# A change to a kernel

A Trainium2 kernel in raw Bass. Each change is traced through the code before it is run; then its result is given, and at the end why.

## The inputs

From the reference program:

~~~python
kernel_name = 'mk_seq_preln_d1_jaxref_r8_8a84ef'
~~~

The reference program's inputs, by name, type and shape:

~~~text
L0_attn_x: float32 [8, 512, 128]
L0_attn_W_qkv: float32 [384, 128]
L0_attn_b_qkv: float32 [384]
L0_attn_W_proj: float32 [128, 128]
L0_attn_b_proj: float32 [128]
L0_ffn_Wg: float32 [128, 8]
L0_ffn_alpha: float32 [8]
L0_ffn_ln_w: float32 [8, 128]
L0_ffn_ln_b: float32 [8, 128]
L0_ffn_fc1_w: float32 [8, 128, 512]
L0_ffn_fc1_b: float32 [8, 512]
L0_ffn_fc2_w: float32 [8, 512, 128]
L0_ffn_fc2_b: float32 [8, 128]
~~~

## The kernel

This version passes the check below. Parts that the changes do not touch are left out, as marked.

~~~python
import math
from contextlib import ExitStack
import numpy as np
import concourse.bass as bass
from concourse import mybir
F32, BF16, U32, I32 = mybir.dt.float32, mybir.dt.bfloat16, mybir.dt.uint32, mybir.dt.int32
ALU = mybir.AluOpType
ACT = mybir.ActivationFunctionType
AX = mybir.AxisListType
P = 128
EPS = 1e-5
NEG = -3.0e38
PARTS = 3
PART_STEP = (0, 2, 3)
STACKED = ((0, 0, 0, 1, 1, 2), (0, 1, 2, 0, 1, 0))
PRODUCTS = len(STACKED[0])
MAX_ROW = P - PARTS
K1, K2 = MAX_ROW, MAX_ROW + PARTS
HPG = 4
BANKFUL = ((4, 1), (3, 1), (2, 2), (1, 4))
UNIT = tuple((blocks, tuple(range(h, h + n))) for blocks, n in BANKFUL for h in range(0, HPG, n))
UNITS = len(UNIT)
ROW_END = tuple(max(u for u in range(UNITS) if UNIT[u][0] == blocks) for blocks in (4, 3, 2, 1))
PV_ORDER = tuple(sorted(range(len(ROW_END)), key=lambda row: ROW_END[row]))
LAG = 24
PV_LAG = 7
FRONT = {"ln_stats": 1, "ln_agg": 3, "xnT": 8, "q": 10, "k": 13, "v": 30}
APPLY = (6, 6, 6, 6)
SPLIT = ((11, 12, 13, 15), (14, 15, 16, 18))
SECOND_HALF = 23
GROUP = {"max_parts": 11, "maxT": 17}
BACK = {"residual": 25, "o_load": 43, "o_invert": 50, "o_spread": 57, "o_scale": 61,
        "proj": 64}
ROUTE = (("r_stats1", 100), ("r_agg1", 103), ("r_xf", 107), ("r_stats2", 108), ("xfT", 109),
         ("r_agg2", 112), ("gate", 114), ("r_z", 116), ("r_top", 118), ("r_exp", 119), ("r_copy", 119),
         ("r_comb", 122), ("rank", 124))
DISPATCH = 127
SLOTS = 6
P_RING = 12
CAP = 4096
TILE = 256
REGION = CAP + TILE
ROW = 132
ID, GATE = 128, 129
EARLY, EARLY_BATCHES = 17, 6
TILES = 39
Z_RING, W_RING, Y_RING = 6, 4, 3
AUX = 8
AHEAD = 3
def build(nc, x, wqT, wkT, wvT, bq, bk, bv, wpT, bp, wg, alpha, wpack, out):
    B, T, C = x.shape
    E = wg.shape[1]
    F = 4 * C
    D = 8
    H = C // D
    NT = T // P
    NG = H // HPG
    G = B * NG
    NK = F // P
    SCALE = float(D) ** -0.5
    extra = {}
    def at(n, *stage):
        extra.setdefault(n, []).append(stage)
    for b in range(1, B):
# ... lines 65 to 82 left out
            for name in BACK:
                at(n + BACK[name], name, g // NG)
    for b in range(B):
        n = NG * UNITS * b
        for name, m in ROUTE:
            at(n + m, name, b)
        for i in range(2 * NT):
            at(n + DISPATCH + 3 * i, "dispatch", b, i)
        if b == EARLY_BATCHES - 1:
            at(n + DISPATCH + 3 * (2 * NT - 1), "table", 0)
        if b == B - 1:
            at(n + DISPATCH, "table", 1)
            at(n + DISPATCH, "pad_rows")
    at(40, "init_rows")
    for i in range(2):
        for part in range(PARTS):
            at(1 + 3 * i + part, "stack", 0, i, part, 1)
    at(0, "init_ones")
    for b in range(2, B):
        at(NG * UNITS * (b - 2) + 20, "load_x", b)
    at(6, "init_blank")
    at(14, "init_experts")
    MISC = ("xnT", "q", "k", "v", "maxT", "proj", "xfT", "gate", "rank")
    schedule, unread = [], []
    def read_misc():
        while unread:
            schedule.append(("read", unread.pop()))
    def add(*stages):
        for s in stages:
            if s[0] in MISC:
                read_misc()
                unread.append(s)
            schedule.append(s)
# ... lines 116 to 122 left out
    END = G * UNITS + LAG
    for n in range(END + PV_LAG + 1):
        read_misc()
        if n < G * UNITS:
            add(("pass1", n))
        if 0 <= n - LAG < G * UNITS:
            add(("pass2", n - LAG))
        pg, pu = divmod(n - LAG - PV_LAG, UNITS)
        if 0 <= pg < G and pu in ROW_END:
            add(("pv", pg, ROW_END.index(pu)))
        add(*extra.pop(n, []))
    add(*(("load", i) for i in range(AHEAD)))
    rest = sorted(extra.items())
    late = [s for n, stages in rest for s in stages]
    LATE = {6: {"r_top": 0, "r_exp": 0, "r_copy": 0, "r_comb": 1, "rank": 3, "dispatch": 4},
            7: {"o_load": 0, "o_invert": 3, "o_spread": 5, "o_scale": 9, "proj": 10, "r_stats1": 11,
                "r_agg1": 11, "r_xf": 13, "r_stats2": 13, "xfT": 14, "r_agg2": 13, "gate": 16, "r_z": 16, "r_top": 17,
                "r_exp": 18, "r_copy": 18, "r_comb": 19, "rank": 21, "dispatch": 22}}
    LATE_TABLE = 22
    placed = {}
    for s in late:
        place = LATE_TABLE if s[0] in ("table", "pad_rows") else LATE[s[1]][s[0]]
        placed.setdefault(place, []).append(s)
    add(("turn_z", 0))
    for i in range(TILES + 1):
        for place in range(3):
            read_misc()
            if place == 0 and i < TILES:
                add(("fc1", i))
                if i + AHEAD < TILES and not EARLY <= i + AHEAD < EARLY + AHEAD:
                    add(("load", i + AHEAD))
            if place == 1:
                if i + 1 < TILES and i + 1 != EARLY:
                    add(("turn_z", i + 1))
                if i > 0:
                    add(("turn_y", i - 1))
            if place == 2 and i < TILES:
                add(("fc2", i))
            add(*placed.pop(3 * i + place, []))
        if i == EARLY - 1:
            read_misc()
            add(*(("load", EARLY + m) for m in range(AHEAD)), ("turn_z", EARLY))
    read_misc()
    assert not placed
    add(*(("y_load", b) for b in range(B)), *(("out", b) for b in range(B)))
# ... lines 168 to 177 left out
    with ExitStack() as ctx:
        def sb(name, shape, dt=F32, life=ctx):
            return life.enter_context(nc.sbuf_tensor(name, shape, dt))
        def sem(name):
            return ctx.enter_context(nc.semaphore(name))
        slots = ctx.enter_context(nc.psum_tensor("slots", [P, SLOTS, 512], F32))
        acc_bank = ctx.enter_context(nc.psum_tensor("acc_bank", [P, 512], F32))
        misc = ctx.enter_context(nc.psum_tensor("misc", [P, 512], F32))
        ident = sb("ident", [P, P])
# ... lines 187 to 198 left out
        tiles_f = sb("tiles_f", [P, TILES])
# ... lines 200 to 216 left out
        xfT = sb("xfT", [P, T])
# ... lines 218 to 239 left out
        through = sb("through", [P, E])
# ... lines 241 to 246 left out
        table_f = sb("table_f", [P, 2, TILES])
        table = sb("table", [P, 2, TILES], I32)
        o_dram = nc.dram_tensor("o_dram", [B, NG, P, T], F32, kind="Internal").ap()
        inv_dram = nc.dram_tensor("inv_dram", [B, H, T], F32, kind="Internal").ap()
        z_dram = nc.dram_tensor("z_dram", [E * REGION + TILE, ROW], F32, kind="Internal").ap()
        y_dram = nc.dram_tensor("y_dram", [2 * B * T + TILE, C], F32, kind="Internal").ap()
        with ExitStack() as attention:
            def sb_a(name, shape, dt=F32):
                return sb(name, shape, dt, attention)
            stack = [list(s) for s in zip(*([sb_a(f"stack_{'qk'[i]}{j}", [P, H, T], BF16) for i in range(2)]
                                            for j in range(2)))]
            v1 = sb_a("v1", [P, 2, NT, H, 32])
            probs = sb_a("probs", [P, P_RING, 512])
            xn = sb_a("xn", [P, NT, C])
            xnT = sb_a("xnT", [P, T])
            qk32 = sb_a("qk32", [P, 2, T])
            parts = sb_a("parts", [P, 2, PARTS, T], BF16)
            row_max = sb_a("row_max", [P, 2, HPG, NT])
            max_parts = sb_a("max_parts", [P, PARTS, NT * HPG], BF16)
            minus = sb_a("minus", [PARTS, T], BF16)
            max_rows = sb_a("max_rows", [PARTS * NT * HPG, 2, P], BF16)
            oT = sb_a("oT", [P, 2, T])
            onT = sb_a("onT", [P, T])
            sums = sb_a("sums", [P, H * T // P])
            o_inv = sb_a("o_inv", [P, T])
        z_in = sb("z_in", [P, Z_RING, TILE // P, ROW])
        w_in = sb("w_in", [P, W_RING, F + NK * C + AUX])
        y_in = sb("y_in", [P, B, NT, 2 * C])
        pair = sb("pair", [P, 2, NT, C])
        hdnT = sb("hdnT", [P, 2, TILE])
        hidden = sb("hidden", [P, 2, NK, TILE])
        yT = sb("yT", [P, 2, TILE])
        y = sb("y", [P, Y_RING, TILE // P, C])
        s_x = [sem(f"s_x{b}") for b in range(B)]
        s_wqkv, s_wp, s_small = (sem(n) for n in ("s_wqkv", "s_wp", "s_small"))
        s_pool = sem("s_pool")
        s_ident = sem("s_ident")
        s_vinit = sem("s_vinit")
        s_minus, s_minus_set = sem("s_minus"), sem("s_minus_set")
        s_zero = [[sem(f"s_zero_{'qk'[i]}{j}") for j in range(2)] for i in range(2)]
        s_ids = sem("s_ids")
        s_ln = sem("s_ln")
        s_stats = sem("s_stats")
# ... lines 290 to 295 left out
        s_stack = [[[sem(f"s_stack_{'qk'[i]}{j}{half}") for half in range(2)] for j in range(2)] for i in range(2)]
        s_pass1, s_max = sem("s_pass1"), sem("s_max")
        s_pass2, s_exp = sem("s_pass2"), sem("s_exp")
# ... lines 299 to 316 left out
        s_tz, s_hdn, s_h, s_gelu = sem("s_tz"), sem("s_hdn"), sem("s_h"), sem("s_gelu")
        s_y, s_yT, s_ty, s_ys = sem("s_y"), sem("s_yT"), sem("s_ty"), sem("s_ys")
        s_add = [sem(f"s_add{j}") for j in range(Y_RING)]
        s_out = sem("s_out")
        def wait(eng, semaphore, value):
            if value > 0:
                eng.wait_ge(semaphore, value)
        def unit_of(n):
            g, u = divmod(n, UNITS)
            blocks, heads = UNIT[u]
            return g, u, blocks * P, heads
        def columns(n, slot):
            _, _, w, heads = unit_of(n)
            return slots[:, slot, 0:len(heads) * w].rearrange("p (h w) -> p h w", w=w)
        def probs_of(n):
            _, _, w, heads = unit_of(n)
            return probs[:, n % P_RING, 0:len(heads) * w].rearrange("p (h w) -> p h w", w=w)
        def wait_slot(eng, stage):
            i = slot_no[stage]
            if i >= SLOTS:
                kind, n = fills[i - SLOTS]
                wait(eng, s_max if kind == "pass1" else s_exp, n + 1)
            return i % SLOTS
        def wait_added(eng, i):
            eng.wait_ge(s_add[i % Y_RING], 32 * (i // Y_RING + 1))
        def wait_filled(eng, stage):
            wait(eng, s_fill, misc_no[stage] + 1)
        def list_of(i):
            return int(i >= EARLY)
        def weights(i):
            return w_in[:, i % W_RING, :]
        def half(bank, i):
            return bank[:, TILE * (i % 2):TILE * (i % 2) + TILE]
        def aux(i, column):
            first = F + NK * C + column
            return w_in[:, i % W_RING, first:first + 1]
        block = ctx.enter_context(nc.Block())
        def walk(handlers, fills_misc=False):
            for s in schedule:
                if s[0] == "read" and not fills_misc:
                    s = s[1]
                elif s[0] in MISC and not fills_misc:
                    continue
                if s[0] in handlers:
                    handlers[s[0]](*s[1:])
        @block.sync
        def _(sp):
            def load_x(b):
                sp.dma_start(xt[:, NT * b:NT * b + NT, :],
                             x[b].rearrange("(n p) c -> p n c", p=P)).then_inc(s_x[b], 16)
# ... lines 367 to 369 left out
            for i, v in enumerate((bq, bk)):
                sp.dma_start(bqk_s[:, i:i + 1], v.rearrange("(p a) -> p a", a=1)).then_inc(s_wqkv, 16)
            sp.dma_start(bv_s[:, :], bv.rearrange("(a c) -> a c", a=1).broadcast_to([P, C])).then_inc(s_wqkv, 16)
            load_x(1)
            sp.dma_start(wp_s[:, :], wpT).then_inc(s_wp, 16)
            sp.dma_start(bp_s[:, :], bp.rearrange("(a c) -> a c", a=1).broadcast_to([P, C])).then_inc(s_wp, 16)
            sp.dma_start(wg_s[:, :], wg).then_inc(s_small, 16)
            sp.dma_start(alpha_s[:, :], alpha.rearrange("(a c) -> a c", a=1).broadcast_to([P, E]))\
              .then_inc(s_small, 16)
            def stack_up(b, i, part, half):
                wait(sp, s_split, split_no[("split", b, i, PART_STEP[part])] + 1)
                if b < 2:
                    sp.wait_ge(s_zero[i][b], 1)
                wait(sp, s_pass2, (b - 2) * NG * UNITS + (half + 1) * NG * UNITS // 2)
                for product in range(PRODUCTS):
                    if STACKED[i][product] == part:
                        r = product * D
                        sp.dma_start(stack[i][b % 2][r:r + D, H // 2 * half:H // 2 * (half + 1), :],
                                     parts[P // 2 * half:P // 2 * (half + 1), i, part, :])\
                          .then_inc(s_stack[i][b % 2][half], 16)
            def init_ones():
                sp.wait_ge(s_minus_set, 1)
                for j in range(2):
                    sp.dma_start(stack[1][j][MAX_ROW:K2, :, :],
                                 minus[:, :].rearrange("p (a t) -> p a t", a=1).broadcast_to([PARTS, H, T]))\
                      .then_inc(s_minus, 16)
            def store_max(g):
                b, hg = divmod(g, NG)
                wait(sp, s_free, misc_no[("maxT", g)] + 1)
                sp.dma_start(stack[0][b % 2][MAX_ROW:K2, HPG * hg:HPG * hg + HPG, :], max_rows[:, g % 2, :])\
                  .then_inc(s_mrow[g % 2], 16)
            def store_o(g):
                b, hg = divmod(g, NG)
                wait(sp, s_pvout, g + 1)
                sp.dma_start(o_dram[b, hg], oT[:, g % 2, :]).then_inc(s_ostore[g % 2], 16)
            def load_o(b):
                for j in range(2):
                    sp.wait_ge(s_ostore[j], 16 * (b + 1) * NG // 2)
                if b > 0:
                    wait_filled(sp, ("proj", b - 1))
                rows = o_dram[b].rearrange("g (h r) t -> g h r t", h=HPG)
                sp.dma_start(onT[:, :], rows[:, :, 0:D, :]).then_inc(s_oload, 16)
                sp.dma_start(sums[:, :], rows[:, :, D, :].rearrange("g h (a t) -> g h a t", t=H * T // P))\
                  .then_inc(s_sums, 16)
            def store_inverse(b):
                wait(sp, s_inv, b + 1)
                sp.dma_start(inv_dram[b].rearrange("h (a t) -> (h a) t", t=H * T // P), sums[:, :])\
                  .then_inc(s_invst, 16)
            def spread_inverse(b):
                sp.wait_ge(s_invst, 16 * (b + 1))
                wait(sp, s_on, b)
                sp.dma_start(o_inv[:, :], inv_dram[b].rearrange("h (a t) -> h a t", a=1).broadcast_to([H, D, T]))\
                  .then_inc(s_invload, 16)
            def init_rows():
                sp.wait_ge(s_blank, 1)
                sp.dma_start(z_dram[E * REGION:E * REGION + TILE, :].rearrange("(p n) w -> p n w", p=P), blank[:, :, :])\
                  .then_inc(s_rows, 16)
            def pad_rows():
                sp.wait_ge(s_ends, 1)
                for e in range(E):
                    end = sp.value_load(ends[0:1, e:e + 1], min_val=REGION * e, max_val=REGION * e + CAP)
                    sp.dma_start(z_dram[bass.ds(end, TILE), :].rearrange("(p n) w -> p n w", p=P), blank[:, :, :])\
                      .then_inc(s_rows, 16)
            def load_y(b):
                for i in range(TILES - Y_RING, TILES):
                    wait_added(sp, i)
                sp.dma_start(y_in[:, b, :, :], y_dram[2 * T * b:2 * T * b + 2 * T, :]
                             .rearrange("(n p j) c -> p n (j c)", p=P, j=2)).then_inc(s_yin[b], 16)
            def store_out(b):
                wait(sp, s_sum, b + 1)
                sp.dma_start(out[b].rearrange("(n p) c -> p n c", p=P), xt[:, NT * b:NT * b + NT, :])\
                  .then_inc(s_out, 16)
            def load_tile(i):
                late = list_of(i)
                sp.wait_ge(s_table, late + 1)
                for j in range(2):
                    sp.wait_ge(s_disp[j], 16 * 2 * NT * (B if late else EARLY_BATCHES) // 2)
                if late:
                    sp.wait_ge(s_rows, 16 * (E + 1))
                row = sp.value_load(table[0:1, 0, i:i + 1], min_val=0, max_val=E * REGION)
                expert = sp.value_load(table[0:1, 1, i:i + 1], min_val=0, max_val=E - 1)
                if i >= Z_RING:
                    wait_added(sp, i - Z_RING)
                sp.dma_start(z_in[:, i % Z_RING, :, :],
                             z_dram[bass.ds(row, TILE), :].rearrange("(p n) w -> p n w", p=P))\
                  .then_inc(s_zin[i % Z_RING], 16)
                wait(sp, s_y, i + 1 - W_RING)
                wait(sp, s_yT, i + 1 - W_RING)
                sp.dma_start(weights(i), wpack[bass.ds(expert, 1), :, :].rearrange("a p w -> (a p) w"))\
                  .then_inc(s_win[i % W_RING], 16)
            walk({"stack": stack_up, "init_ones": init_ones, "load_x": load_x, "maxT": store_max, "o_store": store_o,
                  "o_load": load_o, "o_invert": store_inverse, "o_spread": spread_inverse, "init_rows": init_rows, "pad_rows": pad_rows,
                  "load": load_tile, "y_load": load_y, "out": store_out})
            sp.wait_ge(s_out, 16 * B)
        @block.tensor
        def _(pe):
            def claim(stage):
                wait(pe, s_free, misc_no[stage])
            def transpose_tiles(stage, src):
                for n in range(NT):
                    mm = pe.transpose(misc[:, n * P:n * P + P], src[:, n, :], ident[:, :])
                mm.then_inc(s_fill, 1)
            def turn_xn(b):
                claim(("xnT", b))
                if b == 0:
                    pe.wait_ge(s_ident, 1)
                wait(pe, s_xn, b + 1)
                transpose_tiles(("xnT", b), xn)
            def project(b, i, name):
                claim((name, b))
                pe.wait_ge(s_wqkv, 16 * 6)
                pe.matmul(misc[:, :], wqkv_s[:, i, :], xnT[:, :], start=True, stop=True).then_inc(s_fill, 1)
            def project_v(b):
                claim(("v", b))
                for n in range(NT):
                    mm = pe.matmul(misc[:, n * P:n * P + P], xnT[:, n * P:n * P + P], wqkv_s[:, 2, :],
                                   start=True, stop=True)
                mm.then_inc(s_fill, 1)
            def pass1(n):
                g, u, w, heads = unit_of(n)
# ... lines 490 to 499 left out
                for i, h in enumerate(heads):
                    hh = HPG * hg + h
                    mm = pe.matmul(cols[:, i, :], q[0:K1, hh, blk * P:blk * P + P], k[0:K1, hh, 0:w],
                                   start=False, stop=True, skip_group_check=True)
                mm.then_inc(s_pass1, 1)
            def pass2(n):
                g, u, w, heads = unit_of(n)
# ... lines 507 to 515 left out
                for i, h in enumerate(heads):
                    hh = HPG * hg + h
                    mm = pe.matmul(cols[:, i, :], k[0:K2, hh, blk * P:blk * P + P], q[0:K2, hh, blk * P:T],
                                   start=True, stop=True)
                mm.then_inc(s_pass2, 1)
            def pv(g, row):
                b, hg = divmod(g, NG)
                last = g * UNITS + ROW_END[row]
# ... lines 524 to 527 left out
                for h in range(HPG):
                    u = next(u for u in range(UNITS) if UNIT[u][0] == NT - row and h in UNIT[u][1])
                    p = probs_of(g * UNITS + u)[:, h - UNIT[u][1][0], :]
                    mm = pe.matmul(acc_bank[32 * h:32 * h + 32, row * P:T], v1[:, b % 2, row, HPG * hg + h, :],
                                   p, start=(row == 0), stop=(row == PV_ORDER[-1]), tile_position=(0, 32 * h))
                mm.then_inc(s_pv, 1)
            def turn_max(g):
                claim(("maxT", g))
                wait(pe, s_mpart, 4 * (g + 1))
                pe.transpose(misc[:, :].bitcast(BF16)[0:PARTS * NT * HPG, 0:P],
                             max_parts[:, :, :].rearrange("p a m -> p (a m)"), ident_b[:, :]).then_inc(s_fill, 1)
            def project_out(b):
                claim(("proj", b))
                wait(pe, s_on, b + 1)
                pe.wait_ge(s_wp, 32)
                for n in range(NT):
                    mm = pe.matmul(misc[:, n * P:n * P + P], onT[:, n * P:n * P + P], wp_s[:, :],
                                   start=True, stop=True)
                mm.then_inc(s_fill, 1)
            def turn_xf(b):
                claim(("xfT", b))
                wait(pe, s_xf, b + 1)
                transpose_tiles(("xfT", b), xf)
            def gate(b):
                claim(("gate", b))
                for n in range(NT):
                    mm = pe.matmul(misc[:, n * E:n * E + E], xfT[:, n * P:n * P + P], wg_s[:, :],
                                   start=True, stop=True)
                mm.then_inc(s_fill, 1)
            def rank(b):
                claim(("rank", b))
                pe.wait_ge(s_ident, 1)
# ... lines 560 to 565 left out
                for m in range(NT):
                    mm = pe.matmul(misc[:, NT * E:NT * E + E], ones_b[:, :], sel[:, m, :], start=m == 0,
                                   stop=m == NT - 1, skip_group_check=True)
                mm.then_inc(s_fill, 1)
            def turn_z(i):
                if i == 0:
                    wait(pe, s_exp, G * UNITS)
                pe.wait_ge(s_zin[i % Z_RING], 16 * (i // Z_RING + 1))
                wait(pe, s_hdn, i - 1)
                for n in range(TILE // P):
                    mm = pe.transpose(half(slots[:, NK, :], i)[:, n * P:n * P + P], z_in[:, i % Z_RING, n, 0:C], ident[:, :])
                mm.then_inc(s_tz, 1)
            def fc1(i):
                pe.wait_ge(s_win[i % W_RING], 16 * (i // W_RING + 1))
                wait(pe, s_hdn, i + 1)
                for k in range(NK):
                    wait(pe, s_gelu, NK * (i - 2) + k + 1)
                    pe.matmul(half(slots[:, k, :], i), weights(i)[:, k * P:k * P + P], hdnT[:, i % 2, :], start=True, stop=True)\
                      .then_inc(s_h, 1)
            def fc2(i):
                if i == 0:
                    wait(pe, s_pvout, G)
                wait(pe, s_yT, i - 1)
                for k in range(NK):
                    wait(pe, s_gelu, NK * i + k + 1)
                    mm = pe.matmul(half(acc_bank[:, :], i), weights(i)[:, F + k * C:F + k * C + C], hidden[:, i % 2, k, :],
                                   start=k == 0, stop=k == NK - 1)
                mm.then_inc(s_y, 1)
            def turn_y(i):
                wait(pe, s_yT, i + 1)
                wait(pe, s_ys, i - 1)
                for n in range(TILE // P):
                    mm = pe.transpose(half(slots[:, NK + 1, :], i)[:, n * P:n * P + P], yT[:, i % 2, n * P:n * P + P], ident[:, :])
                mm.then_inc(s_ty, 1)
            walk({"xnT": turn_xn, "q": lambda b: project(b, 0, "q"), "k": lambda b: project(b, 1, "k"),
                  "v": project_v, "pass1": pass1, "pass2": pass2, "pv": pv, "maxT": turn_max,
                  "proj": project_out, "xfT": turn_xf, "gate": gate, "rank": rank,
                  "turn_z": turn_z, "fc1": fc1, "fc2": fc2, "turn_y": turn_y}, fills_misc=True)
        @block.scalar
        def _(act):
            def copy_misc(stage, dst):
                wait_filled(act, stage)
                act.activation(dst, misc[:, :], ACT.Copy).then_inc(s_free, 1)
            def turn_xn(b):
                copy_misc(("xnT", b), xnT[:, :])
            def biased(b, i, name):
                wait_filled(act, (name, b))
                if b > 0:
                    wait(act, s_split, split_no[("split", b - 1, i, 3)] + 1)
                act.activation(qk32[:, i, :], misc[:, :], ACT.Identity, bias=bqk_s[:, i:i + 1]).then_inc(s_free, 1)
            def split(b, i, step):
                if step == 0 and b > 0:
                    for half in range(2):
                        act.wait_ge(s_stack[i][(b - 1) % 2][half], 16 * PRODUCTS * ((b - 1) // 2 + 1))
                if step == 0:
                    wait(act, s_free, misc_no[(("q", b), ("k", b))[i]] + 1)
                if step % 2 == 0:
                    wait(act, s_split, split_no[("split", b, i, step)])
                    act.activation(parts[:, i, step // 2, :], qk32[:, i, :], ACT.Copy).then_inc(s_split, 1)
            def pass2(n):
                slot = slot_no[("pass2", n)] % SLOTS
                wait(act, s_pass2, n + 1)
                if n >= P_RING:
                    old_g, old_u = divmod(n - P_RING, UNITS)
                    row = NT - UNIT[old_u][0]
                    wait(act, s_pv, NT * old_g + PV_ORDER.index(row) + 1)
                act.activation(probs_of(n), columns(n, slot), ACT.Exp, scale=SCALE).then_inc(s_exp, 1)
            def pv_out(g):
                wait(act, s_pv, NT * (g + 1))
                wait(act, s_ostore[g % 2], 16 * (g // 2))
                act.activation(oT[:, g % 2, :], acc_bank[:, :], ACT.Copy).then_inc(s_pvout, 1)
            def copy_z(b):
                wait(act, s_z, b + 1)
                act.activation(z[:, b % 2, 1, :, 0:C], z[:, b % 2, 0, :, 0:C], ACT.Copy).then_inc(s_copy, 1)
            def turn_z(i):
                wait(act, s_tz, i + 1)
                act.wait_ge(s_win[i % W_RING], 16 * (i // W_RING + 1))
                wait(act, s_h, NK * (i - 1))
                act.activation(hdnT[:, i % 2, :], half(slots[:, NK, :], i), ACT.Identity, scale=aux(i, 0), bias=aux(i, 1))\
                   .then_inc(s_hdn, 1)
            def fc1(i):
                wait(act, s_y, i - 1)
                for k in range(NK):
                    wait(act, s_h, NK * i + k + 1)
                    act.activation(hidden[:, i % 2, k, :], half(slots[:, k, :], i), ACT.Gelu_apprx_tanh, bias=aux(i, 2 + k))\
                       .then_inc(s_gelu, 1)
            walk({"xnT": turn_xn, "q": lambda b: biased(b, 0, "q"), "k": lambda b: biased(b, 1, "k"),
                  "split": split, "pass2": pass2, "pv_out": pv_out,
                  "xfT": lambda b: copy_misc(("xfT", b), xfT[:, :]),
                  "r_copy": copy_z, "turn_z": turn_z, "fc1": fc1})
        @block.vector
        def _(dve):
            chain = [0]
            def link(ins):
                ins.then_inc(s_ln, 1)
                chain[0] += 1
                dve.wait_ge(s_ln, chain[0])
            stats_no, variance_no = [0], [0]
            dve.memset(stack[0][0][0:MAX_ROW, :, :].bitcast(F32), 0.0).then_inc(s_zero[0][0], 1)
            def variance(src):
                for n in range(NT):
                    last = dve.bn_stats(stats[:, n, :], src[:, n, :])
                last.then_inc(s_stats, 1)
                stats_no[0] += 1
            def aggregate(*_):
                dve.wait_ge(s_stats, stats_no[0])
                for n in range(NT):
                    last = dve.bn_aggr(mean_var[:, n, :], stats[:, n, :])
                link(last)
                dve.tensor_scalar(var_eps[:, :], mean_var[:, :, 1], EPS, None, ALU.add).then_inc(s_var, 1)
                variance_no[0] += 1
            def normalise(dst, src, tiles=range(NT)):
                wait(dve, s_rstd, variance_no[0])
                for n in tiles:
                    last = dve.tensor_scalar(dst[:, n, :], src[:, n, :], mean_var[:, n, 0:1], rstd[:, n:n + 1],
                                             ALU.subtract, ALU.mult)
                return last
            def ln_stats(b):
                dve.wait_ge(s_x[b], 16)
                variance(xt[:, NT * b:NT * b + NT, :])
            def ln_apply(b, n):
                if n == 0 and b > 0:
                    wait_filled(dve, ("xnT", b - 1))
                ins = normalise(xn, xt[:, NT * b:NT * b + NT, :], (n,))
                if n == NT - 1:
                    ins.then_inc(s_xn, 1)
            def split(b, i, step):
                if step % 2 == 1 and b == 0:
                    wait(dve, s_split, split_no[("split", b, i, step)])
                    dst = qk32[:, i, :] if step == 1 else parts[:, i, 2, :]
                    dve.tensor_tensor(dst, qk32[:, i, :], parts[:, i, step // 2, :], ALU.subtract)\
                       .then_inc(s_split, 1)
            def put_v(b):
                wait_filled(dve, ("v", b))
                if b == 0:
                    dve.wait_ge(s_vinit, 1)
                wait(dve, s_pv, (b - 1) * NG * NT)
                dve.tensor_tensor(v1[:, b % 2, :, :, 0:D],
                                  misc[:, :].rearrange("p (n h d) -> p n h d", h=H, d=D),
                                  bv_s[:, :].rearrange("p (a h d) -> p a h d", a=1, h=H)
                                  .broadcast_to([P, NT, H, D]), ALU.add).then_inc(s_free, 1)
            def pass1(n):
                g, u, w, heads = unit_of(n)
                slot = slot_no[("pass1", n)] % SLOTS
                wait(dve, s_pass1, n + 1)
                if u == 0 and g >= 2:
                    wait(dve, s_mpart, 4 * (g - 1))
# ... lines 713 to 715 left out
            def turn_max(g):
                wait_filled(dve, ("maxT", g))
                if g >= 2:
                    dve.wait_ge(s_mrow[g % 2], 16 * (g // 2))
                dve.tensor_copy(max_rows[:, g % 2, :], misc[:, :].bitcast(BF16)[0:PARTS * NT * HPG, 0:P])\
                   .then_inc(s_free, 1)
            def invert(b):
                wait(dve, s_sums, 16 * (b + 1))
                dve.reciprocal(sums[:, :], sums[:, :]).then_inc(s_inv, 1)
            def scale_o(b):
                wait(dve, s_oload, 16 * (b + 1))
                wait(dve, s_invload, 16 * (b + 1))
                dve.tensor_tensor(onT[:, :], onT[:, :], o_inv[:, :], ALU.mult).then_inc(s_on, 1)
            def project_out(b):
                wait_filled(dve, ("proj", b))
                wait(dve, s_resid, b + 1)
                tile = xt[:, NT * b:NT * b + NT, :]
                dve.tensor_tensor(tile, misc[:, :].rearrange("p (n c) -> p n c", c=C), tile, ALU.add)\
                   .then_inc(s_free, 1)
            def stats1(b):
                wait(dve, s_free, misc_no[("proj", b)] + 1)
                variance(xt[:, NT * b:NT * b + NT, :])
            def make_xf(b):
                if b > 0:
                    wait_filled(dve, ("xfT", b - 1))
                normalise(xf, xt[:, NT * b:NT * b + NT, :]).then_inc(s_xf, 1)
            def stats2(b):
                dve.wait_ge(s_xf, b + 1)
                variance(xf)
            def make_z(b):
                wait(dve, s_disp[b % 2], 16 * 2 * NT * (b // 2))
                normalise(z[:, b % 2, 0, :, 0:C], xf).then_inc(s_z, 1)
            def gate(b):
                wait_filled(dve, ("gate", b))
                dve.tensor_copy(gate_in[:, :, :], misc[:, 0:NT * E].rearrange("p (n e) -> p n e", e=E))\
                   .then_inc(s_free, 1)
            def top_two(b):
                wait(dve, s_free, misc_no[("gate", b)] + 1)
                for n in range(NT):
                    last = dve.max(top[:, n, :], gate_in[:, n, :])
# ... lines 756 to 768 left out
                if b > 0:
                    wait_filled(dve, ("rank", b - 1))
                dve.tensor_tensor(sel[:, :, :], pick[:, 0, :, :], pick[:, 1, :, :], ALU.add).then_inc(s_sel, 1)
            def combine(b):
                wait(dve, s_second, b + 1)
                link(dve.tensor_scalar(denom[:, :], second[:, :], 1.0, None, ALU.add))
# ... lines 775 to 785 left out
                last.then_inc(s_comb, 1)
            def put_places(b):
                wait_filled(dve, ("rank", b))
                if b == 0:
                    link(dve.tensor_copy(base[:, :], region[:, :]))
                link(dve.tensor_tensor(place_of[:, :, :], misc[:, 0:NT * E].rearrange("p (n e) -> p n e", e=E),
                                       base[:, :].rearrange("p (a e) -> p a e", a=1).broadcast_to([P, NT, E]), ALU.add))
                dve.tensor_tensor(base[:, :], misc[:, NT * E:NT * E + E], base[:, :], ALU.add).then_inc(s_free, 1)
                for j in range(2):
                    last = dve.tensor_tensor(by_place[:, j, :, :], pick[:, j, :, :], place_of[:, :, :], ALU.mult)
                link(last)
                link(dve.tensor_reduce(pos_f[:, :], by_place[:, :, :, :].rearrange("p j n e -> p (j n) e"), AX.X, ALU.add))
                dve.tensor_copy(pos[:, b % 2, :], pos_f[:, :]).then_inc(s_pos, 1)
            def make_table(late):
                t0, t1 = (EARLY, TILES) if late else (0, EARLY)
                n = t1 - t0
                def row(a):
                    return a[:, :].rearrange("p (a e) -> p a e", a=1)
                def column(a):
                    return a.rearrange("p (t a) -> p t a", a=1)
                dve.wait_ge(s_free, misc_no[("rank", B - 1 if late else EARLY_BATCHES - 1)] + 1)
                if late:
                    dve.tensor_copy(ends[:, :], base[:, :]).then_inc(s_ends, 1)
                link(dve.tensor_tensor(counts[:, :], base[:, :], region[:, :], ALU.subtract))
                link(dve.tensor_tensor(over[:, :, :], column(counts[:, :]).broadcast_to([P, E, CAP // TILE]),
                                       row(multiples).broadcast_to([P, E, CAP // TILE]), ALU.is_gt if late else ALU.is_ge))
                if not late:
                    link(dve.tensor_reduce(whole[:, :], over[:, :, 1:CAP // TILE], AX.X, ALU.add))
                    link(dve.tensor_scalar(ahead[:, :], counts[:, :], float(CAP), None, ALU.is_ge))
                    link(dve.tensor_tensor(whole[:, :], whole[:, :], ahead[:, :], ALU.add))
                else:
                    link(dve.tensor_reduce(whole[:, :], over[:, :, :], AX.X, ALU.add))
                    link(dve.tensor_tensor(whole[:, :], whole[:, :], used[:, :], ALU.subtract))
                link(dve.tensor_tensor(summed[:, :, :], row(whole).broadcast_to([P, E, E]), upto[:, :, :], ALU.mult))
                link(dve.tensor_reduce(through[:, :], summed[:, :, :], AX.X, ALU.add))
                link(dve.tensor_tensor(ahead[:, :], through[:, :], whole[:, :], ALU.subtract))
                link(dve.tensor_scalar(start_at[:, :], ahead[:, :], -float(TILE), None, ALU.mult))
                link(dve.tensor_tensor(start_at[:, :], start_at[:, :], region[:, :], ALU.add))
                if late:
                    link(dve.tensor_scalar(used[:, :], used[:, :], float(TILE), None, ALU.mult))
                    link(dve.tensor_tensor(start_at[:, :], start_at[:, :], used[:, :], ALU.add))
                else:
                    link(dve.tensor_scalar(used[:, :], ahead[:, :], -1.0, float(EARLY), ALU.mult, ALU.add))
                    link(dve.tensor_scalar(used[:, :], used[:, :], 0.0, None, ALU.max))
                    link(dve.tensor_tensor(used[:, :], used[:, :], whole[:, :], ALU.min))
                numbers = column(tiles_f[:, 0:n]).broadcast_to([P, n, E])
                dve.tensor_tensor(owner[:, 0:n, :], row(ahead).broadcast_to([P, n, E]), numbers, ALU.is_le)
                link(dve.tensor_tensor(passed[:, 0:n, :], row(through).broadcast_to([P, n, E]), numbers, ALU.is_le))
                link(dve.tensor_tensor(owner[:, 0:n, :], owner[:, 0:n, :], passed[:, 0:n, :], ALU.subtract))
                link(dve.tensor_reduce(covered[:, 0:n], owner[:, 0:n, :], AX.X, ALU.add))
                link(dve.tensor_scalar(covered[:, 0:n], covered[:, 0:n], -float(E * REGION), float(E * REGION), ALU.mult, ALU.add))
                link(dve.tensor_tensor(passed[:, 0:n, :], owner[:, 0:n, :], expert_ids[:, 0:1, :].broadcast_to([P, n, E]),
                                       ALU.mult))
                link(dve.tensor_reduce(table_f[:, 1, t0:t1], passed[:, 0:n, :], AX.X, ALU.add))
                link(dve.scalar_tensor_tensor(passed[:, 0:n, :], numbers, float(TILE), row(start_at).broadcast_to([P, n, E]),
                                              ALU.mult, ALU.add))
                link(dve.tensor_tensor(passed[:, 0:n, :], passed[:, 0:n, :], owner[:, 0:n, :], ALU.mult))
                link(dve.tensor_reduce(table_f[:, 0, t0:t1], passed[:, 0:n, :], AX.X, ALU.add))
                link(dve.tensor_tensor(table_f[:, 0, t0:t1], table_f[:, 0, t0:t1], covered[:, 0:n], ALU.add))
                dve.tensor_copy(table[:, :, t0:t1], table_f[:, :, t0:t1]).then_inc(s_table, 1)
            def fc2(i):
                wait(dve, s_y, i + 1)
                wait(dve, s_ty, i - 1)
                dve.tensor_scalar(yT[:, i % 2, :], half(acc_bank[:, :], i), aux(i, 6), None, ALU.add).then_inc(s_yT, 1)
            def turn_y(i):
                wait(dve, s_ty, i + 1)
                if i >= Y_RING:
                    wait_added(dve, i - Y_RING)
                dve.tensor_tensor(y[:, i % Y_RING, :, :], half(slots[:, NK + 1, :], i).rearrange("p (n c) -> p n c", c=C),
                                  z_in[:, i % Z_RING, :, GATE:GATE + 1].broadcast_to([P, TILE // P, C]), ALU.mult)\
                   .then_inc(s_ys, 1)
            def sum_y(b):
                dve.wait_ge(s_yin[b], 16)
                link(dve.tensor_tensor(pair[:, b % 2, :, :], y_in[:, b, :, 0:C], y_in[:, b, :, C:2 * C], ALU.add))
                tile = xt[:, NT * b:NT * b + NT, :]
                dve.tensor_tensor(tile, pair[:, b % 2, :, :], tile, ALU.add).then_inc(s_sum, 1)
            walk({"y_load": sum_y, "ln_stats": ln_stats, "ln_agg": aggregate, "ln_apply": ln_apply, "split": split, "v": put_v,
                  "pass1": pass1, "maxT": turn_max, "o_invert": invert, "o_scale": scale_o, "proj": project_out,
                  "r_stats1": stats1, "r_agg1": aggregate, "r_xf": make_xf, "r_stats2": stats2,
                  "r_agg2": aggregate, "r_z": make_z, "gate": gate, "r_top": top_two,
                  "r_comb": combine, "rank": put_places, "table": make_table, "fc2": fc2, "turn_y": turn_y})
        @block.gpsimd
        def _(pool):
            steps = [0]
            def link(ins):
                ins.then_inc(s_pool, 1)
                steps[0] += 1
                pool.wait_ge(s_pool, steps[0])
            link(pool.memset(minus_half[:, :], -0.5))
            link(pool.memset(euler[:, :], math.e))
# ... lines 876 to 888 left out
            def rsqrt(*_):
                variance_no[0] += 1
                wait(pool, s_var, variance_no[0])
                pool.tensor_tensor(rstd[:, :], var_eps[:, :], minus_half[:, :], ALU.pow).then_inc(s_rstd, 1)
            def second_gate(b):
                wait(pool, s_diff, b + 1)
                pool.tensor_tensor(second[:, :], euler[:, :], diff[:, :], ALU.pow).then_inc(s_second, 1)
            def init_stacks():
                pool.wait_ge(s_xn, 1)
                pool.memset(stack[1][0][0:MAX_ROW, :, :].bitcast(F32), 0.0).then_inc(s_zero[1][0], 1)
            def init_second():
                for i in range(2):
                    pool.memset(stack[i][1][0:MAX_ROW, :, :].bitcast(F32), 0.0).then_inc(s_zero[i][1], 1)
            def init_v(*_):
                link(pool.memset(v1[:, :, :, :, :].rearrange("p i n h d -> p (i n h) d"), 0.0))
                pool.memset(v1[:, :, :, :, D:D + 1].rearrange("p i n h d -> p (i n h) d"), 1.0).then_inc(s_vinit, 1)
                pool.wait_ge(s_vinit, 1)
            def init_experts():
# ... lines 907 to 918 left out
            def init_blank():
                link(pool.memset(blank[:, :, :], 0.0))
                link(pool.memset(z[:, :, :, :, GATE + 1:ROW].rearrange("p b j n w -> p (b j n) w"), 0.0))
                pool.iota(blank[:, :, ID].bitcast(I32), pattern=[[1, TILE // P]], base=2 * B * T,
                          channel_multiplier=TILE // P).then_inc(s_blank, 1)
            def dispatch(b, i):
                j, n = divmod(i, NT)
                wait(pool, s_pos, b + 1)
                wait(pool, s_comb, b + 1)
                wait(pool, s_copy if j else s_z, b + 1)
                pool.indirect_dma_start(out=z_dram[:, :],
                                        out_offset=bass.IndirectOffsetOnAxis(ap=pos[:, b % 2, i:i + 1], axis=0),
                                        in_=z[:, b % 2, j, n, :], in_offset=None).then_inc(s_disp[b % 2], 16)
            def split(b, i, step):
                if step % 2 == 1 and b > 0:
                    wait(pool, s_split, split_no[("split", b, i, step)])
                    dst = qk32[:, i, :] if step == 1 else parts[:, i, 2, :]
                    pool.tensor_tensor(dst, qk32[:, i, :], parts[:, i, step // 2, :], ALU.subtract)\
                        .then_inc(s_split, 1)
            def pass2(n):
                g, u, w, heads = unit_of(n)
                wait(pool, s_exp, n + 1)
                diag = probs_of(n)[:, :, 0:P]
                pool.affine_select(out=diag, in_=diag, compare_op=ALU.is_ge, fill=0.0, base=0,
                                   pattern=[[0, len(heads)], [1, P]], channel_multiplier=-1).then_inc(s_cut, 1)
            def split_max(g):
                wait(pool, s_max, UNITS * (g + 1))
                if g > 0:
                    wait_filled(pool, ("maxT", g - 1))
                source = row_max[:, g % 2, :, :].rearrange("p h n -> p (h n)")
                for step in range(4):
# ... lines 950 to 955 left out
                    ins.then_inc(s_mpart, 1)
                    pool.wait_ge(s_mpart, 4 * g + step + 1)
            def residual(b):
                wait(pool, s_xn, b + 1)
                pool.wait_ge(s_wp, 32)
                tile = xt[:, NT * b:NT * b + NT, :]
                pool.tensor_tensor(tile, tile, bp_s[:, :].rearrange("p (a c) -> p a c", a=1)
                                   .broadcast_to([P, NT, C]), ALU.add).then_inc(s_resid, 1)
            def turn_y(i):
                wait(pool, s_ys, i + 1)
                for n in range(TILE // P):
                    pool.indirect_dma_start(out=y_dram[:, :],
                                            out_offset=bass.IndirectOffsetOnAxis(
                                                ap=z_in[:, i % Z_RING, n, ID:ID + 1].bitcast(U32), axis=0),
                                            in_=y[:, i % Y_RING, n, :], in_offset=None, bounds_check=2 * B * T - 1, oob_is_err=False)\
                        .then_inc(s_add[i % Y_RING], 16)
# ... lines 972 to 974 left out
NAMES = ("x", "wqT", "wkT", "wvT", "bq", "bk", "bv", "wpT", "bp", "wg", "alpha", "wpack")
def kernel(L0_attn_x, L0_attn_W_qkv, L0_attn_b_qkv, L0_attn_W_proj, L0_attn_b_proj, L0_ffn_Wg, L0_ffn_alpha,
# ... lines 977 to 982 left out
    C = w_qkv.shape[1]
    E, F = _np.shape(L0_ffn_fc1_b)
# ... lines 985 to 997 left out
    for name, value in zip(NAMES, values):
        a = _np.ascontiguousarray(value)
        arrays[f"in_{name}"] = a
        args.append(nc.dram_tensor(f"in_{name}", a.shape, _mybir.dt.from_np(a.dtype), kind="ExternalInput").ap())
    out = nc.dram_tensor("out", arrays["in_x"].shape, _mybir.dt.float32, kind="ExternalOutput").ap()
# ... lines 1003 to 1006 left out
~~~

## The check

Each version is built for the chip and then run in the instruction-level simulator with its race detector on. The run must end, and the outputs must be finite and agree with the reference within bounds. A version can fail by a data race, a semaphore race, a deadlock, NaN or inf, wrong values, a read of memory that it has not written, or a refusal by the build. The simulator fills memory that was never written with NaN and refuses most reads of bytes that still belong to an earlier tile. The race detector takes semaphore waits and drains, with what follows from them, as order. Queue order serves between TensorE's matmuls and transposes, except in the row-tile case below; on another engine it does not order a compute instruction's write after an earlier compute instruction's read, whatever the distance. It also counts as data races, when nothing orders them, two engines on one PSUM bank and 32-partition quadrant, reads included; two matmuls from different row tiles of one tiling mode into one bank and quadrant; and two Pool instructions in which different Q7 cores both read or both write the same 16 partitions, the cores being counted from each operand's start partition. A wait on an engine's compute instruction covers its earlier compute instructions. Most reads of SBUF or PSUM bytes last written under another tensor's name are refused, padding included.

## Change 1, to the kernel above

~~~diff
--- before.py
+++ after.py
@@ -44,9 +44,11 @@
 ID, GATE = 128, 129
 EARLY, EARLY_BATCHES = 17, 6
 TILES = 39
-Z_RING, W_RING, Y_RING = 6, 4, 3
+Z_RING, W_RING, YT_RING, Y_RING = 12, 6, 3, 8
 AUX = 8
-AHEAD = 3
+AHEAD = 5
+EARLIEST, FIRST_LOADS = 2, 376
+FIRST_TABLE = 354
 def build(nc, x, wqT, wkT, wvT, bq, bk, bv, wpT, bp, wg, alpha, wpack, out):
     B, T, C = x.shape
     E = wg.shape[1]
@@ -89,10 +91,14 @@
         for i in range(2 * NT):
             at(n + DISPATCH + 3 * i, "dispatch", b, i)
         if b == EARLY_BATCHES - 1:
-            at(n + DISPATCH + 3 * (2 * NT - 1), "table", 0)
+            at(FIRST_TABLE, "spans", 0)
+            at(FIRST_TABLE + 1, "table", 0)
         if b == B - 1:
+            at(n + DISPATCH, "spans", 1)
             at(n + DISPATCH, "table", 1)
             at(n + DISPATCH, "pad_rows")
+    for i in range(EARLIEST):
+        at(FIRST_LOADS, "load", i)
     at(40, "init_rows")
     for i in range(2):
         for part in range(PARTS):
@@ -131,20 +137,20 @@
         if 0 <= pg < G and pu in ROW_END:
             add(("pv", pg, ROW_END.index(pu)))
         add(*extra.pop(n, []))
-    add(*(("load", i) for i in range(AHEAD)))
     rest = sorted(extra.items())
     late = [s for n, stages in rest for s in stages]
     LATE = {6: {"r_top": 0, "r_exp": 0, "r_copy": 0, "r_comb": 1, "rank": 3, "dispatch": 4},
-            7: {"o_load": 0, "o_invert": 3, "o_spread": 5, "o_scale": 9, "proj": 10, "r_stats1": 11,
-                "r_agg1": 11, "r_xf": 13, "r_stats2": 13, "xfT": 14, "r_agg2": 13, "gate": 16, "r_z": 16, "r_top": 17,
-                "r_exp": 18, "r_copy": 18, "r_comb": 19, "rank": 21, "dispatch": 22}}
-    LATE_TABLE = 22
+            7: {"o_load": -1, "o_invert": 2, "o_spread": 4, "o_scale": 8, "proj": 10 + 4, "r_stats1": 11 + 4,
+                "r_agg1": 11 + 4, "r_xf": 13 + 4, "r_stats2": 13 + 4, "xfT": 14 + 5, "r_agg2": 13 + 5, "gate": 16 + 5,
+                "r_z": 16 + 5, "r_top": 17 + 5, "r_exp": 18 + 5, "r_copy": 18 + 5, "r_comb": 19 + 5, "rank": 21 + 5,
+                "dispatch": 22 + 5}}
+    LATE_OTHER = {"spans": 22 + 5, "pad_rows": 22 + 5, "table": 24 + 5}
     placed = {}
     for s in late:
-        place = LATE_TABLE if s[0] in ("table", "pad_rows") else LATE[s[1]][s[0]]
+        place = LATE_OTHER[s[0]] if s[0] in LATE_OTHER else LATE[s[1]][s[0]]
         placed.setdefault(place, []).append(s)
-    add(("turn_z", 0))
-    for i in range(TILES + 1):
+    add(("load", EARLIEST), *placed.pop(-1), *(("load", i) for i in range(EARLIEST + 1, AHEAD)), ("turn_z", 0))
+    for i in range(TILES + 2):
         for place in range(3):
             read_misc()
             if place == 0 and i < TILES:
@@ -154,8 +160,8 @@
             if place == 1:
                 if i + 1 < TILES and i + 1 != EARLY:
                     add(("turn_z", i + 1))
-                if i > 0:
-                    add(("turn_y", i - 1))
+                if i > 1:
+                    add(("turn_y", i - 2))
             if place == 2 and i < TILES:
                 add(("fc2", i))
             add(*placed.pop(3 * i + place, []))
@@ -253,14 +259,15 @@
         with ExitStack() as attention:
             def sb_a(name, shape, dt=F32):
                 return sb(name, shape, dt, attention)
-            stack = [list(s) for s in zip(*([sb_a(f"stack_{'qk'[i]}{j}", [P, H, T], BF16) for i in range(2)]
-                                            for j in range(2)))]
-            v1 = sb_a("v1", [P, 2, NT, H, 32])
-            probs = sb_a("probs", [P, P_RING, 512])
+            even = [sb_a(f"stack_{name}0", [P, H, T], BF16) for name in "qk"]
             xn = sb_a("xn", [P, NT, C])
             xnT = sb_a("xnT", [P, T])
             qk32 = sb_a("qk32", [P, 2, T])
             parts = sb_a("parts", [P, 2, PARTS, T], BF16)
+            odd = [sb_a(f"stack_{name}1", [P, H, T], BF16) for name in "qk"]
+            stack = list(zip(even, odd))
+            v1 = sb_a("v1", [P, 2, NT, H, 32])
+            probs = sb_a("probs", [P, P_RING, 512])
             row_max = sb_a("row_max", [P, 2, HPG, NT])
             max_parts = sb_a("max_parts", [P, PARTS, NT * HPG], BF16)
             minus = sb_a("minus", [PARTS, T], BF16)
@@ -271,12 +278,12 @@
             o_inv = sb_a("o_inv", [P, T])
         z_in = sb("z_in", [P, Z_RING, TILE // P, ROW])
         w_in = sb("w_in", [P, W_RING, F + NK * C + AUX])
+        hdnT = sb("hdnT", [P, 2, TILE])
+        hidden = sb("hidden", [P, 2, NK, TILE])
+        yT = sb("yT", [P, YT_RING, TILE])
+        y = sb("y", [P, Y_RING, TILE // P, C])
         y_in = sb("y_in", [P, B, NT, 2 * C])
         pair = sb("pair", [P, 2, NT, C])
-        hdnT = sb("hdnT", [P, 2, TILE])
-        hidden = sb("hidden", [P, 2, NK, TILE])
-        yT = sb("yT", [P, 2, TILE])
-        y = sb("y", [P, Y_RING, TILE // P, C])
         s_x = [sem(f"s_x{b}") for b in range(B)]
         s_wqkv, s_wp, s_small = (sem(n) for n in ("s_wqkv", "s_wp", "s_small"))
         s_pool = sem("s_pool")
@@ -441,6 +448,9 @@
                   .then_inc(s_out, 16)
             def load_tile(i):
                 late = list_of(i)
+                if i == 0:
+                    sp.wait_ge(s_pass1, G * UNITS)
+                    sp.wait_ge(s_pass2, (B - 1) * NG * UNITS)
                 sp.wait_ge(s_table, late + 1)
                 for j in range(2):
                     sp.wait_ge(s_disp[j], 16 * 2 * NT * (B if late else EARLY_BATCHES) // 2)
@@ -595,7 +605,8 @@
                 wait(pe, s_yT, i + 1)
                 wait(pe, s_ys, i - 1)
                 for n in range(TILE // P):
-                    mm = pe.transpose(half(slots[:, NK + 1, :], i)[:, n * P:n * P + P], yT[:, i % 2, n * P:n * P + P], ident[:, :])
+                    mm = pe.transpose(half(slots[:, NK + 1, :], i)[:, n * P:n * P + P], yT[:, i % YT_RING, n * P:n * P + P],
+                                      ident[:, :])
                 mm.then_inc(s_ty, 1)
             walk({"xnT": turn_xn, "q": lambda b: project(b, 0, "q"), "k": lambda b: project(b, 1, "k"),
                   "v": project_v, "pass1": pass1, "pass2": pass2, "pv": pv, "maxT": turn_max,
@@ -796,13 +807,11 @@
                 link(last)
                 link(dve.tensor_reduce(pos_f[:, :], by_place[:, :, :, :].rearrange("p j n e -> p (j n) e"), AX.X, ALU.add))
                 dve.tensor_copy(pos[:, b % 2, :], pos_f[:, :]).then_inc(s_pos, 1)
-            def make_table(late):
-                t0, t1 = (EARLY, TILES) if late else (0, EARLY)
-                n = t1 - t0
-                def row(a):
-                    return a[:, :].rearrange("p (a e) -> p a e", a=1)
-                def column(a):
-                    return a.rearrange("p (t a) -> p t a", a=1)
+            def row(a):
+                return a[:, :].rearrange("p (a e) -> p a e", a=1)
+            def column(a):
+                return a.rearrange("p (t a) -> p t a", a=1)
+            def make_spans(late):
                 dve.wait_ge(s_free, misc_no[("rank", B - 1 if late else EARLY_BATCHES - 1)] + 1)
                 if late:
                     dve.tensor_copy(ends[:, :], base[:, :]).then_inc(s_ends, 1)
@@ -828,6 +837,9 @@
                     link(dve.tensor_scalar(used[:, :], ahead[:, :], -1.0, float(EARLY), ALU.mult, ALU.add))
                     link(dve.tensor_scalar(used[:, :], used[:, :], 0.0, None, ALU.max))
                     link(dve.tensor_tensor(used[:, :], used[:, :], whole[:, :], ALU.min))
+            def make_table(late):
+                t0, t1 = (EARLY, TILES) if late else (0, EARLY)
+                n = t1 - t0
                 numbers = column(tiles_f[:, 0:n]).broadcast_to([P, n, E])
                 dve.tensor_tensor(owner[:, 0:n, :], row(ahead).broadcast_to([P, n, E]), numbers, ALU.is_le)
                 link(dve.tensor_tensor(passed[:, 0:n, :], row(through).broadcast_to([P, n, E]), numbers, ALU.is_le))
@@ -845,8 +857,8 @@
                 dve.tensor_copy(table[:, :, t0:t1], table_f[:, :, t0:t1]).then_inc(s_table, 1)
             def fc2(i):
                 wait(dve, s_y, i + 1)
-                wait(dve, s_ty, i - 1)
-                dve.tensor_scalar(yT[:, i % 2, :], half(acc_bank[:, :], i), aux(i, 6), None, ALU.add).then_inc(s_yT, 1)
+                wait(dve, s_ty, i + 1 - YT_RING)
+                dve.tensor_scalar(yT[:, i % YT_RING, :], half(acc_bank[:, :], i), aux(i, 6), None, ALU.add).then_inc(s_yT, 1)
             def turn_y(i):
                 wait(dve, s_ty, i + 1)
                 if i >= Y_RING:
@@ -863,7 +875,7 @@
                   "pass1": pass1, "maxT": turn_max, "o_invert": invert, "o_scale": scale_o, "proj": project_out,
                   "r_stats1": stats1, "r_agg1": aggregate, "r_xf": make_xf, "r_stats2": stats2,
                   "r_agg2": aggregate, "r_z": make_z, "gate": gate, "r_top": top_two,
-                  "r_comb": combine, "rank": put_places, "table": make_table, "fc2": fc2, "turn_y": turn_y})
+                  "r_comb": combine, "rank": put_places, "spans": make_spans, "table": make_table, "fc2": fc2, "turn_y": turn_y})
         @block.gpsimd
         def _(pool):
             steps = [0]
~~~

### Trace

1. The hunks, in order.
- Constants: `Z_RING` 6→12, `W_RING` 4→6, `Y_RING` 3→8, new `YT_RING` 3, `AHEAD` 3→5, `EARLIEST` 2, `FIRST_LOADS` 376, `FIRST_TABLE` 354.
- `table` splits into `spans` and `table`; list 0 at steps 354 and 355; loads 0 and 1 at step 376.
- `LATE[7]` is retimed, `o_load` at place -1; `LATE_OTHER` is new.
- Tile loop: one more trip; `turn_y` moves from `i - 1` to `i - 2`. This touches `slots[:, NK + 1]`, `s_ty`, `s_ys`, `s_yT`.
- SBUF order changes inside `attention` and after it, which changes what `w_in`, `hdnT`, `hidden`, `yT`, `y` lie over.
- `load_tile(0)` gains waits on `s_pass1` and `s_pass2`.
- PE `turn_y` and DVE `fc2` index `yT` by `YT_RING`; the DVE wait becomes `s_ty >= i + 1 - YT_RING`.

2. Numbers. `ID, GATE = 128, 129` gives C = 128, so F = 512, NK = 4, H = 16, NG = 4; T = 512, NT = 4; B = 8 from `LATE`. `BANKFUL` gives 4 + 4 + 2 + 1 = 11 units. G·UNITS = 352, END = 376, and the main loop ends at n = 383. Check: batch 6 `rank` is at 264 + 124 = 388, past 383, and `LATE[6]` holds it; `gate` at 378 is not in `LATE[6]`. The count agrees.

3. Early table. Batch 5 `rank` is at 220 + 124 = 344, before `spans` at 354. `base` is next written by batch 6 `rank`, in the tile loop. Loads at 376 wait `s_disp[j] >= 16·8·6/2 = 384`; the last batch-5 dispatch is at 347 + 21 = 368, earlier. Late list: `rank` 7 at place 26, `spans` and `pad_rows` at 27, `table` at 29; `read_misc()` at place 27 puts the read of `rank` first. The highest place, 29, lies before `load` 17 after trip 16.

4. PSUM layout of the expert phase. `slots[:, NK + 1, :]` is slot 5, one bank of 512 fp32. `half(bank, i)` takes columns `256·(i % 2)` onward, so tiles i and i + 1 share the bank on all 128 partitions. PE `turn_y(i)` writes it; DVE `turn_y(i)` reads it and increments `s_ys`. The Trainium skill, page "PSUM — Partial Sum Buffer", states that two engines on one bank and quadrant collide even at disjoint columns. The check counts this as a race. So PE `turn_y(j)` has to be ordered after DVE `turn_y(j - 1)`, though they touch different halves.

5. How the old code ordered that pair. PE `turn_y(j)` has `wait(pe, s_yT, i + 1)` and `wait(pe, s_ys, i - 1)`. The second covers DVE `turn_y(j - 2)` only. Old DVE order: `fc2(0)`, `turn_y(0)`, `fc2(1)`, `turn_y(1)`, since `turn_y(j - 1)` sat at trip j place 1 and `fc2(j)` at trip j place 2. The wait `s_yT >= j + 1` is on DVE `fc2(j)`, and a wait on an engine's compute instruction covers its earlier compute instructions, among them `turn_y(j - 1)`. The `s_yT` wait closed the bank.

6. The new order. `turn_y(j)` is at trip j + 2, place 1.
- DVE: `fc2(0)` (trip 0), `fc2(1)` (trip 1), `turn_y(0)` (trip 2 place 1), `fc2(2)` (trip 2 place 2), `turn_y(1)` (trip 3), `fc2(3)`.
- PE: trip 2: `fc1(2)`, `turn_z(3)`, `turn_y(0)`, `fc2(2)`; trip 3: `fc1(3)`, `turn_z(4)`, `turn_y(1)`.

Question: is PE `turn_y(1)`, writing columns 256 to 511 of slot 5, ordered after DVE `turn_y(0)`, reading columns 0 to 255?
- Own waits: `s_yT >= 2` is DVE `fc2(1)`, which now precedes DVE `turn_y(0)`. `s_ys >= 0` is skipped by `wait`.
- PE `fc2(2)`: `wait(pe, s_yT, i - 1)` is `s_yT >= 1`, DVE `fc2(0)`. The `s_gelu` waits lead to ACT.
- ACT `fc1` and `turn_z` wait on `s_y`, `s_h`, `s_tz`, all PE, and on `s_win`.
- PE `fc1(3)` and `turn_z(4)` wait `s_win[3]`, `s_zin[4]`. Loads 3 and 4 were issued before trip 0; `wait_added` needs i ≥ 12, and `s_yT >= i + 1 - 6` is not positive.
- The `misc` chain: `rank` 6 at place 3 claims on `s_free` from stages before trip 2. The next `MISC` stage is `proj` 7 at place 14, trip 4, after PE `turn_y(1)` at place 10. `o_scale` at place 8 increments `s_on`, which PE waits on only in `proj`.

No wait reaches DVE `turn_y(0)`. DVE `turn_y(0)` waits `s_ty >= 1`, which orders it after PE `turn_y(0)` only. The DVE read and the PE write of slot 5 stand unordered.

7. A middle and the last trip. For j = 20, trip 22: `s_yT >= 21` is DVE `fc2(20)` at trip 20 place 2, while DVE `turn_y(19)` is at trip 21 place 1, later. `s_ys >= 19` covers `turn_y(18)`. `turn_z(23)` rests on load 23, whose `wait_added(11)` reaches tile 11; `fc1(22)` rests on `s_yT >= 17`. The gap is open here too. For j = 38, trip 40: DVE runs `fc2(38)` at trip 38, `turn_y(37)` at trip 39; `s_ys >= 37` covers `turn_y(36)`. Open again.

8. `acc_bank` halves. PE `fc2(i)` against DVE `fc2(i - 1)`: its own wait `s_yT >= i - 1` covers DVE `fc2(i - 2)`. In the old order PE `turn_y(i - 1)` came just before, waiting `s_yT >= i`. Now PE `turn_y(i - 2)` comes before, waiting `s_yT >= i - 1`. For i = 1 the old `turn_y(0)` waited `s_yT >= 1`; now no `turn_y` precedes `fc2(1)`, and `wait(pe, s_yT, 0)` is skipped. The claim for `rank` 6 at place 3 rests on a free given before the tile loop, ahead of DVE `fc2(0)`. PE `fc2(1)` writing columns 256 to 511 of `acc_bank` is therefore unordered against DVE `fc2(0)` reading columns 0 to 255. This comes at trip 1, earlier than step 6.

9. `yT` ring. DVE `fc2(i)` waits `s_ty >= i - 2`, PE `turn_y(i - 3)`, the last reader of slot `i % 3`; that stage is at trip i - 1. Closed, with no cycle.

10. Aliasing, bytes per partition. `even` 0 to 32768; `xn`, `xnT`, `qk32`, `parts` to 47104; `odd` from there. `z_in` is 12·2·132·4 = 12672; `w_in` 6·1032·4 = 24768, ending at 37440; `hdnT` to 39488; `hidden` to 47680. Loads 0 and 1 land in `even`, last read by batch 6 `pass2`, covered by `s_pass2 >= 308`. `yT` and `y` reach 58944, inside `odd[0]`, written after `s_exp >= 352`. The post-attention total is about 95 KiB, under the attention total of about 128 KiB. The waits inside `pass1` and `pass2` are left out.

11. Weighing. The first fault should be the `acc_bank` pair of step 8 at tile 1, followed by slot 5 of step 6. Both are missing orders on every schedule, a PSUM bank conflict between TensorE and VectorE. No deadlock or refusal was found ahead of them, so a data race is expected.

Verdict before the run: it fails with a data race (chance of passing: 5 in 100).

### Result

The version failed with a data race.

~~~text
PsumBankConflict: PSUM bank conflict (core 0): PE WRITE(acc_bank) and the earlier DVE READ(acc_bank) both use PSUM bank 6, partitions 0-31, and nothing orders them: the earlier instruction is DVE instruction #928 and engine PE is only synchronized with DVE instructions through #918.
Prior Instruction I-10091 : DVE TensorScalarPtr wait:S[s_y]>=1 out=[dt.float32@yT_set:[[768, 128], [1, 256]]] in=[dt.float32@acc_bank_set:[[512, 128], [1, 256]], dt.float32@w_in_set+1030:[[6192, 128], [1, 1]]] op0=AluOpType.add reverse0=False op1=AluOpType.bypass reverse1=False apply_transpose=False is_tensor_scalar_addr=False is_scalar_tensor_tensor=False is_tensor_tensor_scan=False negate_second_output=False  update:S[s_yT]++1
Current Instruction I-5505 :  PE Matmult wait:S[s_gelu]>=5 out=[dt.float32@acc_bank_set+256:[[512, 128], [1, 256]]] in=[dt.float32@hidden_set+1024:[[2048, 128], [1, 256]], dt.float32@w_in_set+1544:[[6192, 128], [1, 128]]] start_tensor_calc=True stop_tensor_calc=False tile_size=(128, 128) tile_position=(0, 0) 
~~~

## Trying a fix

Step 8 found it: the PE write at `acc_bank_set+256`, waiting `s_gelu>=5`, is `fc2(1)`; DVE #928, waiting `s_y>=1`, is `fc2(0)`; PE knows DVE only through #918. `fc2` needs `s_yT >= i`. Step 6's slot 5 gap needs `s_ys >= i`.

~~~diff
--- before.py
+++ after.py
@@ -596,5 +596,5 @@
                 if i == 0:
                     wait(pe, s_pvout, G)
-                wait(pe, s_yT, i - 1)
+                wait(pe, s_yT, i)
                 for k in range(NK):
                     wait(pe, s_gelu, NK * i + k + 1)
@@ -604,5 +604,5 @@
             def turn_y(i):
                 wait(pe, s_yT, i + 1)
-                wait(pe, s_ys, i - 1)
+                wait(pe, s_ys, i)
                 for n in range(TILE // P):
                     mm = pe.transpose(half(slots[:, NK + 1, :], i)[:, n * P:n * P + P], yT[:, i % YT_RING, n * P:n * P + P],
~~~

PE `fc2(i)` now follows the DVE read of tile i - 1 in `acc_bank`, and PE `turn_y(i)` follows the DVE read of tile i - 1 in slot 5. Both awaited stages stand earlier in the schedule, and the DVE side waits only on older PE work, so no cycle arises. No space or count changes. The remaining risk is a hidden fault in the new SBUF overlay, the early loads or the left-out lines; the printed waits appear to cover them. Chance of passing: 85 in 100.

The patched version passed the check.

The run confirms that the two waits together give a clean build and a race-free run; it was not run on a chip. The patch cures the fault. The slot 5 line was not tested alone. The patch gives up the overlap of PE `fc2(i)` and `turn_y(i)` with the preceding tile's DVE read; the later `turn_y` stays. "the DVE side waits only on older PE work" is false: from tile 8, `wait_added(dve, i - Y_RING)` waits on Pool-issued DMAs.

## Why change 1 failed

The deciding rule is that of the check and of the Trainium skill, page "PSUM — Partial Sum Buffer": two engines on one bank and quadrant collide even at disjoint columns. By that page a chip on which the two overlap in time raises `PSUM_COLLISION` and the reader can get wrong data (not run on a chip). Before the change, PE `turn_y(i - 1)` just ahead of `fc2(i)` protected `acc_bank`: its `s_yT` wait reached DVE `fc2(i - 1)`.

The trace in hindsight. Step 8 decided it, and step 11 ranked it first. Step 8 rested in part on left-out lines of PE `rank`, whose waits it did not flag; the message settles this, PE being ordered only through #918. Step 2 inferred the shapes; the row of 6192 = 6·1032 in `w_in_set` confirms the weight sizes. The slot 5 gap of steps 6 and 7 holds by the code, but no run showed it alone: the patched version closes both. Step 10 worked out the allocator's placement and checked loads 0 and 1 alone of the first five; the patched version passed with that layout unchanged.

To carry over. When a stage is moved to a later trip of a pipelined loop, list the waits it carried on its engine and check which neighbours were ordered by them alone. Where consecutive tiles share a PSUM bank by column halves on the same quadrants, and another engine reads them, the TensorE write of tile i needs an order after the read of tile i - 1, not only tile i - 2.
